# A change to a kernel

A Trainium2 kernel in raw Bass. Each change is traced through the code before it is run; then its result is given, and at the end why.

## The inputs

From the reference program:

~~~python
kernel_name = 'mk_seq_preln_d1_jaxref_r8_c86fb0'
~~~

The reference program's inputs, by name, type and shape:

~~~text
L0_attn_x: float32 [2, 1024, 512]
L0_attn_w_q: float32 [512, 512]
L0_attn_w_k: float32 [512, 128]
L0_attn_w_v: float32 [512, 128]
L0_attn_w_o: float32 [512, 512]
L0_ffn_gate_w: float32 [1376, 512]
L0_ffn_up_w: float32 [1376, 512]
L0_ffn_down_w: float32 [512, 1376]
L0_ffn_gate_a: float32 [16, 512]
L0_ffn_gate_b: float32 [1376, 16]
L0_ffn_up_a: float32 [16, 512]
L0_ffn_up_b: float32 [1376, 16]
L0_ffn_down_a: float32 [16, 1376]
L0_ffn_down_b: float32 [512, 16]
~~~

## The kernel

This version passes the check below. Parts that the changes do not touch are left out, as marked.

~~~python
from contextlib import ExitStack
import concourse.bass as bass
from concourse import mybir
ALU = mybir.AluOpType
ACT = mybir.ActivationFunctionType
F32 = mybir.dt.float32
F32R = mybir.dt.float32r
BF16 = mybir.dt.bfloat16
AX_X = mybir.AxisListType.X
P = 128
BATCH, SEQ, D = 2, 1024, 512
HEADS, KV_HEADS = 32, 8
HD = D // HEADS
KVD = HD * KV_HEADS
FH = 1376
# ... lines 16 to 18 left out
DT = D // P
CHUNK = 512
CHUNKS = BATCH * SEQ // CHUNK
CT = CHUNK // P
HT = -(-FH // P)
GU = DT * FH
WCOLS = 2 * GU + HT * D
PAIRS = BATCH * HEADS // 2
KT = SEQ // P
STEPS = PAIRS * KT
# ... lines 29 to 34 stand in the diff
STD_STEP = 30
T_STEP = 5
PARTS = 3
Q_PARTS = (0, 0, 1, 0, 1, 2)
K_PARTS = (0, 1, 0, 2, 1, 0)
QROWS = HD * len(Q_PARTS)
KROWS = QROWS + PARTS
SBANK = (4, 5, 6, 4)
PVBANK = 7
PIECE = WCOLS // PAIRS
LORA_A_COLS = 2 * D + HT * P
LORA_B_COLS = 2 * FH + D
EVENTS = PAIRS * (MAXUNITS + 1)
def events_before(i, r):
    units = 2 * (r + LEAD)
    if isinstance(i, int) and i == TURNS - 1:
        units = min(units, TURN * 2)
    return units + max(0, r // KT + 1 + (r % KT > T_STEP))
def build(nc, x, w_q, w_k, w_v, w_o, w_ffn, lora_a, lora_b, qs, ks, os_, rs, x2s, out):
    ctx = ExitStack()
    with ctx:
        def sem(name):
            return ctx.enter_context(nc.semaphore(name))
# ... lines 58 to 60 left out
        cursor = [base]
        def region(start):
            cursor[0] = start
        def at(name, shape, dt):
            size = 1
            for n in shape[1:]:
                size *= n
            nbytes = size * (2 if dt == BF16 else 4)
            t = nc.alloc_sbuf_tensor_at(name, shape, dt, offset=cursor[0])
            cursor[0] += -(-nbytes // 32) * 32
            return t
# ... lines 72 to 74 left out
        R2 = cursor[0]
        w_hi = at("w_hi", [P, WCOLS], F32R)
        R3 = cursor[0]
        region(R1)
        w_sum = at("w_sum", [P, WCOLS], F32)
        region(R1)
        w_raw = at("w_raw", [P, DT, 2 * D + 2 * KVD], F32)
        la_raw = at("la_raw", [P, LORA_A_COLS], F32)
        lb_raw = at("lb_raw", [P, LORA_B_COLS], F32)
# ... lines 84 to 91 stand in the diff
        assert cursor[0] <= R3
        region(R3)
        wo_hi = at("wo_hi", [P, DT, D], F32R)
        wo_lo = at("wo_lo", [P, DT, D], F32R)
# ... lines 96 to 102 left out
        sums = at("sums", [P, 8 * 2 * CHUNK // P], F32)
        R4 = cursor[0]
        v_all = at("v_all", [P, BATCH * KV_HEADS * KT * HD], F32)
        RQ = cursor[0]
        qaug = [at(f"qaug{i}", [P, 2, SEQ], BF16) for i in range(2)]
        kaug = [at("kaug0", [P, SEQ], BF16)]
        v_cur = [at("v_cur0", [P, KT, 32], F32)]
        stage = [at(f"stage{i}", [P, PIECE], F32) for i in range(2)]
        cursor[0] = R4 + 4 * (2 * DT * CHUNK + CT * D)
        qaug += [at(f"qaug{i}", [P, 2, SEQ], BF16) for i in range(2, 4)]
        kaug += [at("kaug1", [P, SEQ], BF16)]
        v_cur += [at("v_cur1", [P, KT, 32], F32)]
# ... lines 115 to 120 stand in the diff
        mparts = [at(f"mparts{i}", [P, P], BF16) for i in range(2)]
        mturned = [at(f"mturned{i}", [PARTS * MAXUNITS, P], BF16) for i in range(2)]
        region(RP)
# ... lines 124 to 130 stand in the diff
        region(R4)
        oh = at("oh", [P, DT, CHUNK], F32R)
        ol = at("ol", [P, DT, CHUNK], F32R)
        xz = at("xz", [P, CT, D], F32)
        z2h = at("z2h", [P, DT, CHUNK], F32R)
        z2l = at("z2l", [P, DT, CHUNK], F32R)
        act = [at(f"act{i}", [P, CHUNK], F32) for i in range(2)]
        hh = [at(f"hh{i}", [P, CHUNK], F32R) for i in range(2)]
        hl = [at(f"hl{i}", [P, CHUNK], F32R) for i in range(2)]
        x2 = [at(f"x2_{i}", [P, D], F32) for i in range(CT)]
        psum = ctx.enter_context(nc.psum_tensor("psum", [P, 8 * 512], F32))
        bank = [psum[:, 512 * i:512 * (i + 1)] for i in range(8)]
# ... lines 143 to 148 stand in the diff
        s_ones = sem("ones_set")
        s_whi = sem("proj_weights_hi")
        s_wlo = sem("proj_weights_lo")
        s_wo = sem("wo_split")
        s_la = sem("lora_split")
        s_st = sem("ln_stats")
        s_mv = sem("ln_mean_var")
        s_sd = sem("ln_std")
# ... lines 157 to 159 left out
        s_zh = sem("z_hi")
        s_zl = sem("z_lo")
        s_proj = sem("projected")
        s_q1 = sem("part1")
        s_res = sem("part1_rest")
        s_q2 = sem("part2")
        s_q3 = sem("part3")
        s_vev = sem("v_kept")
        s_qst = [sem(f"qk_stored{i}") for i in range(2)]
        s_lp = sem("lora_product")
        s_lev = [sem("lora_kept_act"), sem("lora_kept_dve")]
# ... lines 171 to 179 left out
        s_mred = sem("max_reduced")
        s_pp = sem("max_split_steps")
# ... lines 182 to 214 left out
        lora_tiles = []
        for which in range(2):
            for d in range(DT):
                for c0 in range(0, FH, 512):
                    n = min(512, FH - c0)
                    lora_tiles.append((which * D + d * P, which * FH + c0, n, which * GU + d * FH + c0))
        for h in range(HT):
            lora_tiles.append((2 * D + h * P, 2 * FH, D, 2 * GU + h * D))
# ... lines 223 to 226 left out
        def down_w(w, h, n):
            return w[0:n, 2 * GU + h * D:2 * GU + (h + 1) * D]
# ... lines 229 to 231 left out
            + [("G", 8, 0), ("G", 9, 1), ("G", 10, 0), ("T", 0, 1), ("T", 1, 0)]
        LAST_USES = [u for u in USES if u[0] == "G"]
        PER = len(USES)
# ... lines 235 to 240 stand in the diff
        def hidden_read(engine, c, h):
            if h == 0:
                if not isinstance(c, int) or c > 0:
# ... lines 244 to 247 left out
        def _(sp):
            def load_x(c, j):
                if c:
                    sp.wait_ge(s_z, CT * (c - 1) + j + 1)
                t = CT * c + j
                sp.dma_start(xin[:, j, :], x[t * P:(t + 1) * P, :]).then_inc(s_x[j], 16)
            for j in range(CT):
                load_x(0, j)
            sp.dma_start(w_raw[:, :, 0:D], w_q.rearrange("(t p) n -> p t n", p=P)).then_inc(s_w, 16)
# ... lines 257 to 278 stand in the diff
                    sp.dma_start(qaug[r % 4][HD * s:HD * (s + 1), :, :],
                                 qs[part, bass.ds(row, 2 * HD), :].rearrange("(h d) n -> d h n", d=HD))\
                      .then_inc(s_q[r % 4], 16)
            def load_k(i, r):
                row = (2 * i + r) * HD
# ... lines 284 to 289 stand in the diff
            def place_max(i, r):
                last = isinstance(i, int) and 4 * i + r == PAIRS - 1
                sp.wait_ge(s_mred, EVENTS if last else 68 * i + 17 * r + 21)
                for part in range(PARTS):
                    sp.dma_start(qaug[r % 4][QROWS + part:QROWS + part + 1, :, :],
                                 mturned[r % 2][MAXUNITS * part:MAXUNITS * (part + 1), :])\
                      .then_inc(s_mrow[r % 2], 16)
            def store_o(i, r):
                sp.wait_ge(s_ev, 4 * i + r + 1)
# ... lines 299 to 307 stand in the diff
            place_max(0, 0)
            sum_rows = os_.rearrange("(r k) n -> r k n", k=32)
            o_rows = os_.rearrange("(g h r) n -> g h r n", h=2, r=32)
# ... lines 311 to 320 left out
            def load_o(c):
# ... lines 322 to 326 left out
                for kk in range(DT):
                    g = b * HEADS + kk * 8
                    sp.dma_start(o_in[:, kk, :], o_rows[g:g + 8, h, 0:HD, :]).then_inc(s_oc[kk], 16)
                    sp.dma_start(den[:, kk, :], inv_rows[g:g + 8, h:h + 1, :].broadcast_to((8, HD, CHUNK)))\
                      .then_inc(s_oc[kk], 16)
            def load_xz(c):
                if c:
                    sp.wait_ge(s_full, use_index(c - 1, 0))
                sp.dma_start(xz[:, :, :], x[c * CHUNK:(c + 1) * CHUNK, :].rearrange("(j p) n -> p j n", p=P))\
# ... lines 336 to 339 left out
            def turn(i, last):
                first = isinstance(i, int) and i == 0
                for r in range(4):
# ... lines 343 to 347 left out
                    if not last:
                        sp.wait_ge(s_score, 4 * KT * (4 * i + r + 1))
                        load_q(i, r + 4)
                        if r % 2:
                            load_k(i, r // 2 + 2)
# ... lines 353 to 357 left out
                    if r == 3 and not first:
# ... lines 359 to 363 left out
                    if r == 0 and not first:
                        load_sums(i - 1)
                    if r == 2 and not first:
                        store_inverted(i - 1)
            turn(0, False)
            with sp.Fori(1, TURNS - 1) as i:
# ... lines 370 to 374 left out
            def load_x2(c):
                if c == 0:
                    sp.wait_ge(s_x2st, 16)
                for j in range(CT):
                    if c:
                        sp.wait_ge(s_out[j], 16 * c)
                    sp.dma_start(x2[j][:, :], x2s[c, :, j * D:(j + 1) * D]).then_inc(s_x2l[j], 16)
            for c in range(CHUNKS):
                load_x2(c)
                if c + 1 < CHUNKS:
# ... lines 385 to 391 left out
                    t = CT * c + j
                    sp.dma_start(out[t * P:(t + 1) * P, :], x2[j][:, :]).then_inc(s_out[j], 16)
            for j in range(CT):
# ... lines 395 to 402 stand in the diff
            pool.wait_ge(s_const, 3)
# ... lines 404 to 414 stand in the diff
                step = 4 * n
                parts = [mparts[par][:, MAXUNITS * k:MAXUNITS * (k + 1)] for k in range(PARTS)]
                if not isinstance(i, int) or n > 0:
                    pool.wait_ge(s_wadd, n)
                if not isinstance(i, int) or n > 1:
# ... lines 420 to 422 left out
                pool.tensor_tensor(parts[0], negmax[par][:, :], ones[:, :], ALU.mult).then_inc(s_pp, 1)
                pool.wait_ge(s_pp, step + 1)
                pool.tensor_tensor(mres[:, 0, :], negmax[par][:, :], parts[0], ALU.subtract).then_inc(s_pp, 1)
                pool.wait_ge(s_pp, step + 2)
                pool.tensor_tensor(parts[1], mres[:, 0, :], ones[:, :], ALU.mult).then_inc(s_pp, 1)
                pool.wait_ge(s_pp, step + 3)
                pool.tensor_tensor(mres[:, 1, :], mres[:, 0, :], parts[1], ALU.subtract).then_inc(s_pp, 1)
                pool.wait_ge(s_pp, step + 4)
                pool.tensor_tensor(parts[2], mres[:, 1, :], ones[:, :], ALU.mult).then_inc(s_split, 1)
            def place_v(i, r):
                if not isinstance(i, int) or i > 0 or r >= 2:
                    pool.wait_ge(s_pv, 2 * KT * (2 * i + r - 1))
                pool.tensor_copy(v_cur[r % 2][:, :, 0:HD],
                                 v_all[:, bass.ds((2 * i + r) * KT * HD, KT * HD)]
                                 .rearrange("p (k d) -> p k d", d=HD)).then_inc(s_v, 1)
            def add_lora(n, par, staged):
                cols = bass.ds(n * PIECE, PIECE)
                pool.wait_ge(s_stage[par], staged)
                pool.tensor_tensor(w_sum[:, cols], w_sum[:, cols], stage[par][:, :], ALU.add)\
                    .then_inc(s_wadd, 1)
            def high_weights(n):
                cols = bass.ds(n * PIECE, PIECE)
                pool.tensor_copy(w_hi[:, cols], w_sum[:, cols]).then_inc(s_wh, 1)
            def low_weights(n):
                cols = bass.ds(n * PIECE, PIECE)
                pool.tensor_tensor(w_lo[:, cols], w_sum[:, cols], w_hi[:, cols], ALU.subtract)\
                    .then_inc(s_wl, 1)
            def prepare_pieces(i, r):
                n = 4 * i + r
                add_lora(n, r % 2, 16 * (2 * i + r // 2 + 1))
                if not isinstance(i, int) or n >= 1:
                    high_weights(n - 1)
# ... lines 455 to 466 stand in the diff
            turn(0)
            with pool.Fori(1, TURNS) as i:
                turn(i)
# ... lines 470 to 475 left out
            def norm_o(c):
                for kk in range(DT):
# ... lines 478 to 480 left out
                    pool.tensor_tensor(ol[:, kk, :], o_in[:, kk, :], oh[:, kk, :], ALU.subtract).then_inc(s_ol, 1)
            with pool.Fori(1, CHUNKS) as c:
                norm_o(c)
        @block.scalar
        def _(a):
# ... lines 486 to 503 stand in the diff
                    if n >= 2:
                        done = 3 * c + m // 2 if m % 2 == 0 else 2 * c + m // 2
                        if done:
                            a.wait_ge(s_qst[m % 2], 16 * done)
# ... lines 508 to 513 stand in the diff
                a.activation(kept[:, b, :, CT * h:CT * (h + 1), :],
                             bank[5].rearrange("p (t k d) -> p k t d", t=CT, k=KV_HEADS), ACT.Copy)\
                    .then_inc(s_vev, 1)
# ... lines 517 to 526 stand in the diff
                if s == 0 and r >= 2:
                    a.wait_ge(s_pv, t - 1)
                a.activation(probs[(r % 2) * 4 + s][:, :], bank[SBANK[s]], ACT.Exp, scale=SCALE)\
                    .then_inc(s_exp, 1)
            def keep_o(i, r):
                a.wait_ge(s_pv, KT * (4 * i + r + 1))
                if not isinstance(i, int) or 2 * i + r // 2 > 0:
                    a.wait_ge(s_od[r % 2], 16 * (2 * i + r // 2))
                a.activation(o_raw[r % 2][:, :], bank[PVBANK], ACT.Copy).then_inc(s_ev, 1)
            def step(i, r):
                for s in range(4):
                    exp_tile(i, r, s)
                    if s == 1 and r % KT == 1 and r >= KT:
                        keep_o(i, r // KT - 1)
            for r in range(TURN + 2):
                step(0, r)
            with a.Fori(1, TURNS - 1) as i:
                for r in range(2, TURN + 2):
                    step(i, r)
            for r in range(2, TURN):
                step(TURNS - 1, r)
                if r == STD_STEP:
                    std_of(0, s_sd2, s_mv2)
            def high_o(c, kk):
                n = DT * c + kk
                a.wait_ge(s_on, n + 1)
                a.activation(oh[:, kk, :], o_in[:, kk, :], ACT.Copy).then_inc(s_oh, 1)
            def turned(c, part, k, i):
                a.wait_ge(s_full, k + 1)
                for q in range(2):
                    a.activation(z2h[:, 2 * part + q, :], slot(i, q), ACT.Copy).then_inc(s_zh2, 1)
            def gate(c, h, k, i):
                n = HT * c + h
                rows = rows_of(h)
                a.wait_ge(s_full, k + 1)
                if not (isinstance(c, int) and c == 0 and h < 2):
                    a.wait_ge(s_hl, n if h == 0 else n - 1)
                a.activation(act[h % 2][0:rows, :], slot(i, 0)[0:rows, :], ACT.Silu).then_inc(s_silu, 1)
                a.wait_ge(s_free, k + 1)
                hidden_read(a, c, h)
                a.activation(hh[h % 2][0:rows, :], act[h % 2][0:rows, :], ACT.Copy).then_inc(s_hh, 1)
# ... lines 568 to 570 left out
            def chunk(c, last):
                k = 0
                for what, n, i in (LAST_USES if last else USES):
                    at_k = use_index(c, k)
                    if what == "G":
# ... lines 576 to 578 left out
                        if not last and n == 9:
                            std_of(c + 1, s_sd2, s_mv2)
# ... lines 581 to 584 left out
            with a.Fori(1, CHUNKS - 1) as c:
                chunk(c, False)
            chunk(CHUNKS - 1, True)
        @block.vector
        def _(v):
            def stats_of(j, src, loaded, count, stat):
                v.wait_ge(loaded, count)
                v.bn_stats(stats[:, j, :], src[:, j, :]).then_inc(stat, 1)
            def rstd_of(c, stds, rstds):
# ... lines 594 to 652 stand in the diff
                    u = 2 * (r + LEAD) + q
                    pair, unit = u // MAXUNITS, u % MAXUNITS
                    if unit == 0 and (pair >= 2 or not isinstance(i, int) or i > 0):
                        v.wait_ge(s_split, 4 * i + pair - 1)
                    v.wait_ge(s_max, 68 * i + e + q + 1)
                    v.tensor_reduce(negmax[pair % 2][:, unit:unit + 1], maxslot[(e + q) % 2], AX_X, ALU.max,
                                    negate=True).then_inc(s_mred, 1)
                if turned:
                    e += units
                    pair = r // KT + 1
                    v.wait_ge(s_max, 68 * i + e + 1)
                    if not isinstance(i, int) or 2 * i + pair // 2 > 0:
                        v.wait_ge(s_mrow[pair % 2], 16 * PARTS * (2 * i + pair // 2))
# ... lines 666 to 678 stand in the diff
                    if r == INVERT_STEP:
                        invert(i - 1)
            for r in range(TURN):
                max_step(TURNS - 1, r, units_in(TURNS - 1, r), r % KT == T_STEP and r < TURN - KT)
                if r == INVERT_STEP:
                    invert(TURNS - 2)
            for kk in range(DT):
# ... lines 686 to 690 left out
                v.tensor_tensor(ol[:, kk, :], o_in[:, kk, :], oh[:, kk, :], ALU.subtract).then_inc(s_ol, 1)
# ... lines 692 to 708 left out
            def norm2(c):
                rstd_of(c, s_sd2, s_rs2)
                v.wait_ge(s_x2st, 16 * (c + 1))
                for j in range(CT):
                    v.tensor_scalar(xz[:, j, :], xz[:, j, :], mv[:, j, 0:1], rstd[:, j:j + 1],
                                    ALU.subtract, ALU.mult).then_inc(s_z2, 1)
            def low_turned(c, part, i):
                for q in range(2):
                    v.wait_ge(s_zh2, DT * c + 2 * part + q + 1)
                    v.tensor_tensor(z2l[:, 2 * part + q, :], slot(i, q), z2h[:, 2 * part + q, :],
                                    ALU.subtract).then_inc((s_zl2, s_free)[q], 1)
            def hidden(c, h, k, i, means):
                n = HT * c + h
                rows = rows_of(h)
# ... lines 723 to 725 left out
                v.tensor_tensor(act[h % 2][0:rows, :], slot(i, 1)[0:rows, :], act[h % 2][0:rows, :],
# ... lines 727 to 731 left out
                v.tensor_tensor(hl[h % 2][0:rows, :], act[h % 2][0:rows, :], hh[h % 2][0:rows, :],
                                ALU.subtract).then_inc(s_hl, 1)
            def add_out(c):
                for j in range(CT):
                    v.wait_ge(s_accr, CT * c + j + 1)
                    v.wait_ge(s_x2l[j], 16 * (c + 1))
                    v.tensor_tensor(x2[j][:, :], bank[j], x2[j][:, :], ALU.add).then_inc(s_acc, 1)
# ... lines 739 to 762 left out
            with v.Fori(1, CHUNKS - 1) as c:
                chunk(c, False)
            chunk(CHUNKS - 1, True)
        @block.tensor
        def _(pe):
            def product(dst, lhs, rhs, first, last):
                n = len(lhs)
                for t, ((lh, ll), (rh, rl)) in enumerate(zip(lhs, rhs)):
                    pe.matmul(dst, lh, rh, start=first and t == 0, stop=False)
                    pe.matmul(dst, ll, rh, start=False, stop=False)
                    ins = pe.matmul(dst, lh, rl, start=False, stop=last and t == n - 1)
                return ins
            def turn_rows(c):
                if not isinstance(c, int) or c > 0:
                    pe.wait_ge(s_zl, DT * c)
                for j in range(CT):
                    pe.wait_ge(s_z, CT * c + j + 1)
                    for d in range(DT):
                        ins = pe.transpose(bank[d][:, j * P:(j + 1) * P], z[:, j, d * P:(d + 1) * P],
# ... lines 782 to 827 stand in the diff
                pair, unit = u // MAXUNITS, u % MAXUNITS
                if unit == 0 and half == 0:
                    pe.wait_ge(s_q[pair % 4], 16 * 6 * (i + pair // 4 + 1))
                    if pair % 2 == 0:
                        pe.wait_ge(s_k[pair // 2 % 2], 16 * 6 * (i + pair // 4 + 1))
                if half == 0 and (not isinstance(i, int) or 68 * i + e >= 2):
                    pe.wait_ge(s_mred, 68 * i + e - 1)
                head, qt = unit // KT, unit % KT
                ins = pe.matmul(maxslot[e % 2][:, half * 512:(half + 1) * 512],
                                qaug[pair % 4][0:QROWS, head, qt * P:(qt + 1) * P],
                                kaug[pair // 2 % 2][0:QROWS, half * 512:(half + 1) * 512],
                                start=True, stop=True)
                if half:
                    ins.then_inc(s_max, 1)
            def turn_max(i, r, units):
                e = events_before(i, r) + units
                pair = r // KT + 1
                pe.wait_ge(s_split, 4 * i + pair + 1)
# ... lines 846 to 851 stand in the diff
                if kt == 0 and s == 0:
                    pe.wait_ge(s_mrow[pair % 2], 16 * PARTS * (2 * i + pair // 2 + 1))
                if s == 3:
                    pe.wait_ge(s_exp, 4 * t + 1)
                elif not isinstance(i, int) or t > 0:
                    pe.wait_ge(s_exp, 4 * t - (0, 2, 1)[s])
                head, half = s // 2, s % 2
                pe.matmul(bank[SBANK[s]], kaug[pair // 2 % 2][0:KROWS, kt * P:(kt + 1) * P],
                          qaug[pair % 4][0:KROWS, head, half * CHUNK:(half + 1) * CHUNK],
                          start=True, stop=True).then_inc(s_score, 1)
            def pv(i, r):
                t = TURN * i + r
                pair, kt = r // KT, r % KT
                pe.wait_ge(s_exp, 4 * t + 4)
                if kt == 0:
                    if not isinstance(i, int) or 4 * i + pair > 0:
                        pe.wait_ge(s_ev, 4 * i + pair)
                    pe.wait_ge(s_v, 2 * i + pair // 2 + 1)
                for s in range(4):
                    ins = pe.matmul(bank[PVBANK][32 * s:32 * s + 32, :], v_cur[pair // 2 % 2][:, kt, :],
                                    probs[(r % 2) * 4 + s][:, :], start=kt == 0, stop=kt == KT - 1,
                                    skip_group_check=True)
                ins.then_inc(s_pv, 1)
            def step(i, r, with_pv=True, units=2, turned=True):
                for s in range(4):
                    score(i, r, s)
                    if units:
                        max_unit(i, r, s // 2, s % 2)
                if with_pv:
# ... lines 881 to 895 stand in the diff
                for r in range(1, TURN + 1):
                    step(i, r)
            def free_wait(c, k):
                pe.wait_ge(s_free, use_index(c, 0) if k == 0 else use_index(c, k) - 1)
            def out_project(c, part, i):
                pe.wait_ge(s_ol, DT * (c + 1))
                for q in range(2):
                    rows = slice((2 * part + q) * P, (2 * part + q + 1) * P)
                    ins = product(slot(i, q), [(oh[:, d, rows], ol[:, d, rows]) for d in range(DT)],
                                  [(wo_hi[:, d, :], wo_lo[:, d, :]) for d in range(DT)], True, True)
                ins.then_inc(s_full, 1)
            def turn_rows2(c, part, i):
                pe.wait_ge(s_z2, CT * (c + 1))
                for q in range(2):
                    for j in range(CT):
                        d = 2 * part + q
                        ins = pe.transpose(slot(i, q)[:, j * P:(j + 1) * P], xz[:, j, d * P:(d + 1) * P],
                                           ident[:, :])
                ins.then_inc(s_full, 1)
            def gate_up(c, h, i):
                n = rows_of(h)
                for q, cols in enumerate((gate_w, up_w)):
                    ins = product(slot(i, q)[0:n, :], [(cols(w_hi, d, h, n), cols(w_lo, d, h, n)) for d in range(DT)],
                                  [(z2h[:, d, :], z2l[:, d, :]) for d in range(DT)], True, True)
                ins.then_inc(s_full, 1)
            def down(c, h):
                n = rows_of(h)
                pe.wait_ge(s_hl, HT * c + h + 1)
                if h == 0 and (not isinstance(c, int) or c > 0):
                    pe.wait_ge(s_acc, CT * c)
                for j in range(CT):
                    rows = slice(j * P, (j + 1) * P)
                    ins = product(bank[j], [(hh[h % 2][0:n, rows], hl[h % 2][0:n, rows])],
                                  [(down_w(w_hi, h, n), down_w(w_lo, h, n))], h == 0, h == HT - 1)
                    if h == HT - 1:
                        ins.then_inc(s_accr, 1)
                    elif j == CT - 1:
                        ins.then_inc(s_down, 1)
            for r in range(1, TURN):
                step(TURNS - 1, r, units=2 if r < TURN - LEAD else 0, turned=r < TURN - KT)
                if r == O_STEPS[0]:
                    pe.wait_ge(s_mred, EVENTS)
                    pe.wait_ge(s_wo, 2)
# ... lines 939 to 944 left out
            pv(TURNS - 1, TURN - 1)
# ... lines 946 to 964 left out
            with pe.Fori(1, CHUNKS - 1) as c:
                chunk(c, False)
            chunk(CHUNKS - 1, True)
def kernel(**inputs):
# ... lines 969 to 979 left out
    arrays = {
        "x": a["x"].reshape(BATCH * SEQ, D),
        "w_q": a["w_q"], "w_k": a["w_k"], "w_v": a["w_v"], "w_o": a["w_o"],
# ... lines 983 to 990 left out
    args += [
        nc.dram_tensor("q_parts", (PARTS, BATCH * D, SEQ), BF16).ap(),
        nc.dram_tensor("k_parts", (PARTS, BATCH * KVD, SEQ), BF16).ap(),
        nc.dram_tensor("o_sums", (PAIRS * P, CHUNK), F32).ap(),
        nc.dram_tensor("inverted_sums", (PAIRS * 4, CHUNK), F32).ap(),
        nc.dram_tensor("x_plus_attention", (CHUNKS, P, CT * D), F32).ap(),
        nc.dram_tensor("out", (BATCH * SEQ, D), F32, kind="ExternalOutput").ap(),
# ... lines 998 to 1001 left out
~~~

## The check

Each version is built for the chip and then run in the instruction-level simulator with its race detector on. The run must end, and the outputs must be finite and agree with the reference within bounds. A version can fail by a data race, a semaphore race, a deadlock, NaN or inf, wrong values, a read of memory that it has not written, or a refusal by the build. The simulator fills memory that was never written with NaN and refuses most reads of bytes that still belong to an earlier tile. The race detector takes semaphore waits and drains, with what follows from them, as order. Queue order serves between TensorE's matmuls and transposes, except in the row-tile case below; on another engine it does not order a compute instruction's write after an earlier compute instruction's read, whatever the distance. It also counts as data races, when nothing orders them, two engines on one PSUM bank and 32-partition quadrant, reads included; two matmuls from different row tiles of one tiling mode into one bank and quadrant; and two Pool instructions in which different Q7 cores both read or both write the same 16 partitions, the cores being counted from each operand's start partition. A wait on an engine's compute instruction covers its earlier compute instructions. Most reads of SBUF or PSUM bytes last written under another tensor's name are refused, padding included.

## Change 1, to the kernel above

~~~diff
--- before.py
+++ after.py
@@ -29,6 +29,7 @@
 TURN = 4 * KT
 TURNS = STEPS // TURN
 MAXUNITS = 2 * KT
+TURN_BEHIND = 2
 LEAD = 12
 INVERT_STEP = 20
 O_STEPS = (24, 26)
@@ -84,8 +85,8 @@
         region(R2)
         xin = at("xin", [P, CT, D], F32)
         z = at("z", [P, CT, D], F32)
-        zh = at("zh", [P, DT, CHUNK], F32R)
-        zl = at("zl", [P, DT, CHUNK], F32R)
+        zh = [at("zh0", [P, DT, CHUNK], F32R)]
+        zl = [at("zl0", [P, DT, CHUNK], F32R)]
         qp = [at(f"qp{i}", [P, PARTS, CHUNK], BF16) for i in range(2)]
         wp_hi = at("wp_hi", [P, DT, D + 2 * KVD], F32R)
         wp_lo = at("wp_lo", [P, DT, D + 2 * KVD], F32R)
@@ -115,6 +116,7 @@
         RP = cursor[0]
         probs = [at(f"probs{i}", [P, CHUNK], F32) for i in range(8)]
         o_raw = [at(f"o_raw{i}", [P, CHUNK], F32) for i in range(2)]
+        cursor[0] = max(cursor[0], RP + 4 * (LORA_A_COLS + LORA_B_COLS))
         negmax = [at(f"negmax{i}", [P, MAXUNITS], F32) for i in range(2)]
         mres = at("mres", [P, 2, MAXUNITS], F32)
         ones = at("ones", [P, MAXUNITS], F32)
@@ -124,7 +126,11 @@
         la = at("la", [P, LORA_A_COLS], F32R)
         lb = at("lb", [P, LORA_B_COLS], F32R)
         region(RQ)
+        zh += [at("zh1", [P, DT, CHUNK], F32R)]
+        cursor[0] += 2 * SEQ + 4 * KT * 32
+        zl += [at("zl1", [P, DT, CHUNK], F32R)]
         res = [at(f"res{i}", [P, CHUNK], F32) for i in range(2)]
+        assert cursor[0] <= RQ + 4 * (DT * CHUNK + CT * D) + 4 * SEQ * 2
         region(R4)
         den = at("den", [P, DT, CHUNK], F32)
         o_in = at("o_in", [P, DT, CHUNK], F32)
@@ -143,6 +149,7 @@
         maxslot = [psum[:, 0:1024], psum[:, 1024:2048]]
         s_x = [sem(f"x_loaded{j}") for j in range(CT)]
         s_w = sem("proj_weights_loaded")
+        s_wor = sem("wo_loaded")
         s_lora = sem("lora_loaded")
         s_zero = sem("lora_zeroed")
         s_const = sem("constants_set")
@@ -235,6 +242,20 @@
         AHEAD = 4
         def use_index(c, k):
             return AHEAD + PER * c + k
+        def lora_bank(n):
+            return 4 + n % 4
+        def lora_kept(n):
+            k = 3 * (n // 4) + n % 4 + 1
+            return (s_lev[1], n // 4 + 1) if n % 4 == 3 else (s_lev[0], k)
+        LORA_TILES = len(lora_tiles)
+        LORA_KEPT = [sum(n % 4 != 3 for n in range(LORA_TILES)), LORA_TILES // 4]
+        BESIDE_PROJECT = range(-LEAD, -LEAD + 4)
+        BESIDE_V = range(-LEAD + 4, -LEAD + 8)
+        BESIDE_LORA = range(-LEAD + 8, 0)
+        GROUP = -(-LORA_TILES // len(BESIDE_LORA))
+        def lora_group(r):
+            first = GROUP * (r - BESIDE_LORA[0])
+            return range(first, min(LORA_TILES, first + GROUP))
         def slot(i, part):
             return bank[4 + 2 * i + part]
         block = ctx.enter_context(nc.Block())
@@ -257,22 +278,14 @@
             sp.dma_start(w_raw[:, :, D:D + KVD], w_k.rearrange("(t p) n -> p t n", p=P)).then_inc(s_w, 16)
             sp.dma_start(w_raw[:, :, D + KVD:D + 2 * KVD],
                          w_v.rearrange("(t p) n -> p t n", p=P)).then_inc(s_w, 16)
+            for j in range(CT):
+                load_x(1, j)
             sp.dma_start(w_raw[:, :, D + 2 * KVD:2 * D + 2 * KVD],
-                         w_o.rearrange("(t p) n -> p t n", p=P)).then_inc(s_w, 16)
+                         w_o.rearrange("(t p) n -> p t n", p=P)).then_inc(s_wor, 16)
             sp.wait_ge(s_zero, 2)
             for quad in range(4):
                 sp.dma_start(la_raw[32 * quad:32 * quad + RANK, :], lora_a).then_inc(s_lora, 16)
                 sp.dma_start(lb_raw[32 * quad:32 * quad + RANK, :], lora_b).then_inc(s_lora, 16)
-            for c in range(CHUNKS):
-                if c + 1 < CHUNKS:
-                    for j in range(CT):
-                        load_x(c + 1, j)
-                b, h = c // 2, c % 2
-                for m in range(5):
-                    sp.wait_ge(s_q3, 5 * c + m + 1)
-                    dst = (qs[:, b * D + m * P:b * D + (m + 1) * P, h * CHUNK:(h + 1) * CHUNK] if m < 4
-                           else ks[:, b * KVD:(b + 1) * KVD, h * CHUNK:(h + 1) * CHUNK])
-                    sp.dma_start(dst.rearrange("t p n -> p t n"), qp[m % 2][:, :, :]).then_inc(s_qst[m % 2], 16)
             def load_q(i, r):
                 row = (4 * i + r) * 2 * HD
                 for s, part in enumerate(Q_PARTS):
@@ -284,6 +297,25 @@
                 for s, part in enumerate(K_PARTS):
                     sp.dma_start(kaug[r % 2][HD * s:HD * (s + 1), :], ks[part, bass.ds(row, HD), :])\
                       .then_inc(s_k[r % 2], 16)
+            for j in range(CT):
+                load_x(2, j)
+            for c in range(CHUNKS):
+                b, h = c // 2, c % 2
+                if c == CHUNKS - 1:
+                    sp.wait_ge(s_qst[0], 16 * 3 * c)
+                    sp.wait_ge(s_qst[1], 16 * 2 * c)
+                    sp.wait_ge(s_proj, 6 * c)
+                    load_k(0, 0)
+                    for r in range(2):
+                        load_q(0, r)
+                for m in range(5):
+                    sp.wait_ge(s_q3, 5 * c + m + 1)
+                    dst = (qs[:, b * D + m * P:b * D + (m + 1) * P, h * CHUNK:(h + 1) * CHUNK] if m < 4
+                           else ks[:, b * KVD:(b + 1) * KVD, h * CHUNK:(h + 1) * CHUNK])
+                    sp.dma_start(dst.rearrange("t p n -> p t n"), qp[m % 2][:, :, :]).then_inc(s_qst[m % 2], 16)
+                    if m == 3 and c + 3 < CHUNKS:
+                        for j in range(CT):
+                            load_x(c + 3, j)
             def load_piece(i, r):
                 sp.dma_start(stage[r % 2][:, :], w_ffn[:, bass.ds((4 * i + r) * PIECE, PIECE)])\
                   .then_inc(s_stage[r % 2], 16)
@@ -299,9 +331,8 @@
                 sp.dma_start(os_[bass.ds((4 * i + r) * P, P), :], o_raw[r % 2][:, :]).then_inc(s_od[r % 2], 16)
             sp.wait_ge(s_qst[0], 16 * 3 * CHUNKS)
             sp.wait_ge(s_qst[1], 16 * 2 * CHUNKS)
-            for r in range(2):
-                load_k(0, r)
-            for r in range(4):
+            load_k(0, 1)
+            for r in range(2, 4):
                 load_q(0, r)
             for r in range(2):
                 load_piece(0, r)
@@ -395,8 +426,6 @@
                 sp.wait_ge(s_out[j], 16 * CHUNKS)
         @block.gpsimd
         def _(pool):
-            pool.memset(la_raw[:, :], 0.0).then_inc(s_zero, 1)
-            pool.memset(lb_raw[:, :], 0.0).then_inc(s_zero, 1)
             pool.memset(ident[:, :], 0.0).then_inc(s_const, 1)
             pool.memset(ident_b[:, :], 0.0).then_inc(s_const, 1)
             pool.memset(eps[:, :], EPS).then_inc(s_const, 1)
@@ -404,11 +433,20 @@
             for t in (ident, ident_b):
                 pool.affine_select(out=t[:, :], in_=t[:, :], compare_op=ALU.not_equal, fill=1.0, base=0,
                                    pattern=[[-1, P]], channel_multiplier=1).then_inc(s_const, 1)
-            pool.wait_ge(s_w, 64)
+            pool.memset(la_raw[:, :], 0.0).then_inc(s_zero, 1)
+            pool.memset(lb_raw[:, :], 0.0).then_inc(s_zero, 1)
+            pool.wait_ge(s_wor, 16)
             wo_raw = w_raw[:, :, D + 2 * KVD:2 * D + 2 * KVD]
             pool.tensor_scalar(wo_hi[:, :, :], wo_raw, 1.0, None, ALU.mult).then_inc(s_wo, 1)
             pool.wait_ge(s_wo, 1)
             pool.tensor_tensor(wo_lo[:, :, :], wo_raw, wo_hi[:, :, :], ALU.subtract).then_inc(s_wo, 1)
+            pool.wait_ge(s_lora, 16 * 8)
+            pool.tensor_copy(la[:, :], la_raw[:, :]).then_inc(s_la, 1)
+            pool.tensor_copy(lb[:, :], lb_raw[:, :]).then_inc(s_la, 1)
+            for n, (t, raw, q0, q1) in enumerate(((la, la_raw, 2, 4), (lb, lb_raw, 1, 2), (lb, lb_raw, 3, 4))):
+                rows = slice(32 * q0, 32 * q1)
+                pool.wait_ge(s_la, n + 2)
+                pool.tensor_tensor(t[rows, :], raw[rows, :], t[rows, :], ALU.subtract).then_inc(s_la, 1)
             def split_max(i, r):
                 par = r % 2
                 n = 4 * i + r
@@ -455,12 +493,13 @@
                 if not isinstance(i, int) or n >= 2:
                     low_weights(n - 2)
             pool.wait_ge(s_ones, 7)
-            pool.wait_ge(s_vev, CHUNKS)
-            pool.wait_ge(s_lev[0], (len(lora_tiles) + 1) // 2)
-            pool.wait_ge(s_lev[1], len(lora_tiles) // 2)
             def turn(i):
                 for r in range(4):
                     split_max(i, r)
+                    if isinstance(i, int) and i == 0 and r == 0:
+                        pool.wait_ge(s_vev, CHUNKS)
+                        pool.wait_ge(s_lev[0], LORA_KEPT[0])
+                        pool.wait_ge(s_lev[1], LORA_KEPT[1])
                     if r % 2 == 0:
                         place_v(i, r // 2)
                     prepare_pieces(i, r)
@@ -486,18 +525,17 @@
             def std_of(c, stds, count):
                 a.wait_ge(count, CT * (c + 1))
                 a.activation(std[:, :], mv[:, :, 1], ACT.Sqrt, bias=eps[:, 0:1]).then_inc(stds, 1)
-            a.wait_ge(s_w, 64)
-            a.activation(wp_hi[:, :, :], w_raw[:, :, 0:D + 2 * KVD], ACT.Copy).then_inc(s_whi, 1)
             a.wait_ge(s_const, 3)
             std_of(0, s_sd, s_mv)
-            for c in range(CHUNKS):
+            a.wait_ge(s_w, 48)
+            a.activation(wp_hi[:, :, :], w_raw[:, :, 0:D + 2 * KVD], ACT.Copy).then_inc(s_whi, 1)
+            def high_rows(c):
                 for d in range(DT):
                     a.wait_ge(s_tr, DT * c + d + 1)
-                    if c and d == 0:
-                        a.wait_ge(s_proj, 6 * c)
-                    a.activation(zh[:, d, :], bank[d], ACT.Copy).then_inc(s_zh, 1)
-                if c + 1 < CHUNKS:
-                    std_of(c + 1, s_sd, s_mv)
+                    a.activation(zh[(c + 1) % 2][:, d, :], bank[d], ACT.Copy).then_inc(s_zh, 1)
+            high_rows(0)
+            std_of(1, s_sd, s_mv)
+            for c in range(CHUNKS):
                 for m in range(5):
                     n = 5 * c + m
                     a.wait_ge(s_proj, 6 * c + m + 1)
@@ -508,6 +546,10 @@
                     a.activation(qp[m % 2][:, 0, :], bank[(4, 5, 6, 7, 4)[m]], ACT.Copy).then_inc(s_q1, 1)
                     a.wait_ge(s_res, n + 1)
                     a.activation(qp[m % 2][:, 1, :], res[n % 2][:, :], ACT.Copy).then_inc(s_q2, 1)
+                    if m == TURN_BEHIND and c + 1 < CHUNKS:
+                        high_rows(c + 1)
+                        if c + 2 < CHUNKS:
+                            std_of(c + 2, s_sd, s_mv)
                 a.wait_ge(s_proj, 6 * c + 6)
                 b, h = c // 2, c % 2
                 kept = v_all[:, :].rearrange("p (b k t d) -> p b k t d", b=BATCH, k=KV_HEADS, t=KT)
@@ -517,10 +559,12 @@
             a.wait_ge(s_wo, 2)
             a.wait_ge(s_wlo, 1)
             a.wait_ge(s_la, 5)
-            for n in range(0, len(lora_tiles), 2):
-                _, _, cols, at0 = lora_tiles[n]
-                a.wait_ge(s_lp, n + 1)
-                a.activation(w_sum[:, at0:at0 + cols], bank[n % 8][:, 0:cols], ACT.Copy).then_inc(s_lev[0], 1)
+            for n in range(LORA_TILES):
+                if n % 4 != 3:
+                    _, _, cols, at0 = lora_tiles[n]
+                    a.wait_ge(s_lp, n + 1)
+                    a.activation(w_sum[:, at0:at0 + cols], bank[lora_bank(n)][:, 0:cols], ACT.Copy)\
+                        .then_inc(s_lev[0], 1)
             def exp_tile(i, r, s):
                 t = TURN * i + r
                 a.wait_ge(s_score, 4 * t + s + 1)
@@ -594,59 +638,24 @@
                 v.wait_ge(stds, c + 1)
                 v.reciprocal(rstd[:, :], std[:, :]).then_inc(rstds, 1)
                 v.wait_ge(rstds, c + 1)
-            def norm(c):
+            def mean_var(c):
                 for j in range(CT):
                     stats_of(j, xin, s_x[j], 16 * (c + 1), s_st)
                 v.wait_ge(s_st, CT * (c + 1))
                 for j in range(CT):
                     v.bn_aggr(mv[:, j, :], stats[:, j, :]).then_inc(s_mv, 1)
+            def norm(c):
                 rstd_of(c, s_sd, s_rs)
                 if c:
                     v.wait_ge(s_tr, DT * c)
                 for j in range(CT):
                     v.tensor_scalar(z[:, j, :], xin[:, j, :], mv[:, j, 0:1], rstd[:, j:j + 1],
                                     ALU.subtract, ALU.mult).then_inc(s_z, 1)
-            for i in range(2):
-                v.memset(kaug[i][QROWS:KROWS, :], 1.0).then_inc(s_ones, 1)
-                v.memset(v_cur[i][:, :, :], 1.0).then_inc(s_ones, 1)
-            norm(0)
-            v.wait_ge(s_whi, 1)
-            v.tensor_tensor(wp_lo[:, :, :], w_raw[:, :, 0:D + 2 * KVD], wp_hi[:, :, :], ALU.subtract)\
-                .then_inc(s_wlo, 1)
-            for c in range(CHUNKS):
+            def low_rows(c):
                 for d in range(DT):
                     v.wait_ge(s_zh, DT * c + d + 1)
-                    v.tensor_tensor(zl[:, d, :], bank[d], zh[:, d, :], ALU.subtract).then_inc(s_zl, 1)
-                if c == 0:
-                    v.wait_ge(s_lora, 16 * 8)
-                    v.tensor_copy(la[:, :], la_raw[:, :]).then_inc(s_la, 1)
-                    v.tensor_copy(lb[:, :], lb_raw[:, :]).then_inc(s_la, 1)
-                    v.wait_ge(s_la, 2)
-                    for t, raw, q0, q1 in ((la, la_raw, 2, 4), (lb, lb_raw, 1, 2), (lb, lb_raw, 3, 4)):
-                        rows = slice(32 * q0, 32 * q1)
-                        v.tensor_tensor(t[rows, :], raw[rows, :], t[rows, :], ALU.subtract).then_inc(s_la, 1)
-                if c + 1 < CHUNKS:
-                    norm(c + 1)
-                for m in range(5):
-                    n = 5 * c + m
-                    v.wait_ge(s_q1, n + 1)
-                    if n >= 2:
-                        v.wait_ge(s_q2, n - 1)
-                        v.wait_ge(s_q3, n - 1)
-                    v.tensor_tensor(res[n % 2][:, :], bank[(4, 5, 6, 7, 4)[m]], qp[m % 2][:, 0, :], ALU.subtract)\
-                        .then_inc(s_res, 1)
-                    v.wait_ge(s_q2, n + 1)
-                    v.tensor_tensor(qp[m % 2][:, 2, :], res[n % 2][:, :], qp[m % 2][:, 1, :], ALU.subtract)\
-                        .then_inc(s_q3, 1)
-            v.wait_ge(s_wo, 2)
-            for n in range(1, len(lora_tiles), 2):
-                _, _, cols, at0 = lora_tiles[n]
-                v.wait_ge(s_lp, n + 1)
-                v.tensor_copy(w_sum[:, at0:at0 + cols], bank[n % 8][:, 0:cols]).then_inc(s_lev[1], 1)
-            v.wait_ge(s_lp, len(lora_tiles))
-            for i in range(2):
-                v.memset(mparts[i][:, :], 0.0).then_inc(s_ones, 1)
-            v.memset(ones[:, :], 1.0).then_inc(s_ones, 1)
+                    v.tensor_tensor(zl[(c + 1) % 2][:, d, :], bank[d], zh[(c + 1) % 2][:, d, :], ALU.subtract)\
+                        .then_inc(s_zl, 1)
             def max_step(i, r, units, turned):
                 e = events_before(i, r)
                 for q in range(units):
@@ -666,13 +675,58 @@
                     v.tensor_copy(mturned[pair % 2][:, :],
                                   maxslot[e % 2][0:PARTS * MAXUNITS, 0:P // 2].bitcast(BF16))\
                         .then_inc(s_mred, 1)
+            mean_var(0)
+            for i in range(2):
+                v.memset(kaug[i][QROWS:KROWS, :], 1.0).then_inc(s_ones, 1)
+                v.memset(v_cur[i][:, :, :], 1.0).then_inc(s_ones, 1)
+                v.memset(mparts[i][:, :], 0.0).then_inc(s_ones, 1)
+            v.memset(ones[:, :], 1.0).then_inc(s_ones, 1)
+            norm(0)
+            v.wait_ge(s_whi, 1)
+            v.tensor_tensor(wp_lo[:, :, :], w_raw[:, :, 0:D + 2 * KVD], wp_hi[:, :, :], ALU.subtract)\
+                .then_inc(s_wlo, 1)
+            low_rows(0)
+            mean_var(1)
+            norm(1)
+            for c in range(CHUNKS):
+                for m in range(5):
+                    n = 5 * c + m
+                    v.wait_ge(s_q1, n + 1)
+                    if n >= 2:
+                        v.wait_ge(s_q2, n - 1)
+                        v.wait_ge(s_q3, n - 1)
+                    v.tensor_tensor(res[n % 2][:, :], bank[(4, 5, 6, 7, 4)[m]], qp[m % 2][:, 0, :], ALU.subtract)\
+                        .then_inc(s_res, 1)
+                    v.wait_ge(s_q2, n + 1)
+                    v.tensor_tensor(qp[m % 2][:, 2, :], res[n % 2][:, :], qp[m % 2][:, 1, :], ALU.subtract)\
+                        .then_inc(s_q3, 1)
+                    if m == 1 and c + 2 < CHUNKS:
+                        mean_var(c + 2)
+                    if m == TURN_BEHIND and c + 1 < CHUNKS:
+                        low_rows(c + 1)
+                        if c + 2 < CHUNKS:
+                            norm(c + 2)
+                    if m and c == CHUNKS - 1:
+                        max_step(0, BESIDE_PROJECT[m - 1], 2, False)
+            for r in BESIDE_V:
+                max_step(0, r, 2, False)
+            v.wait_ge(s_wo, 2)
+            v.wait_ge(s_la, 5)
+            for r in BESIDE_LORA:
+                max_step(0, r, 2, r % KT == T_STEP)
+                for n in lora_group(r):
+                    if n % 4 == 3:
+                        _, _, cols, at0 = lora_tiles[n]
+                        v.wait_ge(s_lp, n + 1)
+                        v.tensor_copy(w_sum[:, at0:at0 + cols], bank[lora_bank(n)][:, 0:cols])\
+                            .then_inc(s_lev[1], 1)
             def units_in(i, r):
                 return 2 if i < TURNS - 1 or r < TURN - LEAD else 0
             def invert(i):
                 v.wait_ge(s_sum, 16 * (i + 1))
                 v.reciprocal(sums[:, :], sums[:, :]).then_inc(s_inv, 1)
-            for r in range(-LEAD, TURN):
-                max_step(0, r, 2, r % KT == T_STEP and r > -KT)
+            for r in range(TURN):
+                max_step(0, r, 2, r % KT == T_STEP)
             with v.Fori(1, TURNS - 1) as i:
                 for r in range(TURN):
                     max_step(i, r, 2, r % KT == T_STEP)
@@ -782,46 +836,6 @@
                                            ident[:, :])
                         if j == CT - 1:
                             ins.then_inc(s_tr, 1)
-            def project(c):
-                first = isinstance(c, int) and c == 0
-                pe.wait_ge(s_zl, DT * (c + 1))
-                for m in range(5):
-                    if m == 0 and not first:
-                        pe.wait_ge(s_res, 5 * c)
-                    if m == 1 and not first:
-                        pe.wait_ge(s_vev, c)
-                    if m in (2, 3) and not first:
-                        pe.wait_ge(s_res, 5 * c - 4 + m)
-                    if m == 4:
-                        pe.wait_ge(s_res, 5 * c + 1)
-                    w = slice(m * P, (m + 1) * P)
-                    product(bank[(4, 5, 6, 7, 4)[m]],
-                            [(wp_hi[:, d, w], wp_lo[:, d, w]) for d in range(DT)],
-                            [(zh[:, d, :], zl[:, d, :]) for d in range(DT)], True, True).then_inc(s_proj, 1)
-                pe.wait_ge(s_res, 5 * c + 2)
-                w = slice(D + KVD, D + 2 * KVD)
-                for j in range(CT):
-                    rows = slice(j * P, (j + 1) * P)
-                    ins = product(bank[5][:, rows],
-                                  [(zh[:, d, rows], zl[:, d, rows]) for d in range(DT)],
-                                  [(wp_hi[:, d, w], wp_lo[:, d, w]) for d in range(DT)], True, True)
-                ins.then_inc(s_proj, 1)
-            pe.wait_ge(s_const, 5)
-            turn_rows(0)
-            pe.wait_ge(s_wlo, 1)
-            project(0)
-            with pe.Fori(1, CHUNKS) as c:
-                turn_rows(c)
-                project(c)
-            pe.wait_ge(s_la, 5)
-            pe.wait_ge(s_zl, DT * CHUNKS)
-            pe.wait_ge(s_res, 5 * CHUNKS)
-            pe.wait_ge(s_vev, CHUNKS)
-            for n, (acol, bcol, cols, _) in enumerate(lora_tiles):
-                if n >= 8:
-                    pe.wait_ge(s_lev[n % 2], (n - 8) // 2 + 1)
-                pe.matmul(bank[n % 8][:, 0:cols], la[:, acol:acol + P], lb[:, bcol:bcol + cols],
-                          start=True, stop=True).then_inc(s_lp, 1)
             def max_unit(i, r, q, half):
                 e = events_before(i, r) + q
                 u = 2 * (r + LEAD) + q
@@ -846,6 +860,61 @@
                 pe.wait_ge(s_mred, 68 * i + e - 1)
                 pe.transpose(maxslot[e % 2][:, 0:P // 2].bitcast(BF16),
                              mparts[pair % 2][:, :], ident_b[:, :]).then_inc(s_max, 1)
+            def max_units(r):
+                for q in range(2):
+                    for half in range(2):
+                        max_unit(0, r, q, half)
+            def project(c):
+                hi, lo = zh[(c + 1) % 2], zl[(c + 1) % 2]
+                pe.wait_ge(s_zl, DT * (c + 1))
+                for m in range(5):
+                    if m == 0 and c:
+                        pe.wait_ge(s_res, 5 * c)
+                    if m == 1 and c:
+                        pe.wait_ge(s_vev, c)
+                    if m in (2, 3) and c:
+                        pe.wait_ge(s_res, 5 * c - 4 + m)
+                    if m == 4:
+                        pe.wait_ge(s_res, 5 * c + 1)
+                    w = slice(m * P, (m + 1) * P)
+                    product(bank[(4, 5, 6, 7, 4)[m]],
+                            [(wp_hi[:, d, w], wp_lo[:, d, w]) for d in range(DT)],
+                            [(hi[:, d, :], lo[:, d, :]) for d in range(DT)], True, True).then_inc(s_proj, 1)
+                    if m == TURN_BEHIND and c + 1 < CHUNKS:
+                        turn_rows(c + 1)
+                    if m and c == CHUNKS - 1:
+                        max_units(BESIDE_PROJECT[m - 1])
+                pe.wait_ge(s_res, 5 * c + 2)
+                w = slice(D + KVD, D + 2 * KVD)
+                for j in range(CT):
+                    rows = slice(j * P, (j + 1) * P)
+                    ins = product(bank[5][:, rows],
+                                  [(hi[:, d, rows], lo[:, d, rows]) for d in range(DT)],
+                                  [(wp_hi[:, d, w], wp_lo[:, d, w]) for d in range(DT)], True, True)
+                    if j == CT - 1:
+                        ins.then_inc(s_proj, 1)
+                    if c == CHUNKS - 1:
+                        max_units(BESIDE_V[j])
+            pe.wait_ge(s_const, 5)
+            turn_rows(0)
+            pe.wait_ge(s_wlo, 1)
+            for c in range(CHUNKS):
+                project(c)
+            pe.wait_ge(s_la, 5)
+            pe.wait_ge(s_ones, 7)
+            for r in BESIDE_LORA:
+                max_units(r)
+                if r % KT == T_STEP:
+                    turn_max(0, r, 2)
+                if r == BESIDE_LORA[0]:
+                    pe.wait_ge(s_res, 5 * CHUNKS)
+                    pe.wait_ge(s_vev, CHUNKS)
+                for n in lora_group(r):
+                    acol, bcol, cols, _ = lora_tiles[n]
+                    if n >= 4:
+                        pe.wait_ge(*lora_kept(n - 4))
+                    pe.matmul(bank[lora_bank(n)][:, 0:cols], la[:, acol:acol + P], lb[:, bcol:bcol + cols],
+                              start=True, stop=True).then_inc(s_lp, 1)
             def score(i, r, s):
                 t = TURN * i + r
                 pair, kt = r // KT, r % KT
@@ -881,15 +950,8 @@
                     pv(i, r - 1)
                 if r % KT == T_STEP and turned:
                     turn_max(i, r, units)
-            pe.wait_ge(s_lev[0], (len(lora_tiles) + 1) // 2)
-            pe.wait_ge(s_lev[1], len(lora_tiles) // 2)
-            pe.wait_ge(s_ones, 4)
-            for r in range(-LEAD, 0):
-                for q in range(2):
-                    for half in range(2):
-                        max_unit(0, r, q, half)
-                if r % KT == T_STEP and r > -KT:
-                    turn_max(0, r, 2)
+            for i in range(2):
+                pe.wait_ge(s_lev[i], LORA_KEPT[i])
             for r in range(TURN + 1):
                 step(0, r, with_pv=r > 0)
             with pe.Fori(1, TURNS - 1) as i:
~~~

### Trace

1. Hunks in order.
- `TURN_BEHIND = 2`.
- `zh`, `zl` become lists; `zh0`, `zl0` stay in R2.
- The cursor before `negmax` is raised past `la`/`lb`.
- `zh1`, a gap, `zl1`, `res` in RQ, with an assert.
- New `s_wor`.
- LoRA tiles go to banks 4..7; `lora_kept`, the `BESIDE_*` ranges, `GROUP`.
- SP: `load_x(1)` earlier, `w_o` on `s_wor`; the store loop moves down; `load_k(0, 0)` and `load_q(0, 0..1)` at c = 3.
- SP tail: `load_k(0, 1)`, `load_q(0, 2..3)`.
- Pool: takes over the `la`/`lb` split (`s_la`); the `s_vev`/`s_lev` waits move behind the first `split_max`.
- ACT: `s_w` 48, `high_rows`, `std_of` ahead, LoRA copies for n % 4 != 3.
- DVE: `mean_var` split from `norm`, memsets early, `low_rows`, early `max_step`, LoRA copies for n % 4 == 3.
- PE: `project` unrolled, `turn_rows` inside it, early `max_units`, LoRA groups, final waits.

2. RQ layout, in bytes from RQ. qaug0 0..4096, qaug1 ..8192, kaug0 ..10240, v_cur0 ..11264, stage0/1 (PIECE = 16640/32 = 520 floats, 2080 B each) ..15424. New: zh1 0..8192, gap 3072, zl1 11264..19456, res 19456..23552. RQ = R4 + 8192 and qaug2 starts at R4 + 24576 = RQ + 16384, so qaug2 is 16384..20480, qaug3 ..24576, kaug1 from 24576. The assert bound is 16384 + 8192 = 24576 and holds. zh1 aliases qaug0/1; zl1 aliases stage and qaug2; res aliases qaug2/3; kaug0 and v_cur0 fall in the gap.

3. zh1/zl1 serve chunks 0 and 2. Can `load_q(0, 0..1)` overwrite zh1 under its readers? `sp.wait_ge(s_proj, 6 * c)` = 18 covers project(2); low_rows(2) precedes the DVE ops behind `s_q3` 15, already waited on. The rows loaded are batch 0, stored in chunks 0 and 1, covered by `s_qst` 144 and 96. Each `s_qst` store is waited on by ACT before the next on that slot. qaug2/3 and stage load after `s_qst` 192/128, which follow `s_q3` 20 and so every use of res and zl1. `load_piece` and qaug2 are ordered.

4. high_rows lost `a.wait_ge(s_proj, 6 * c)`. high_rows(c+1) writes `zh[c % 2]`, last read by project(c−1). `s_tr` comes from turn_rows(c+1), issued after project(c−1) on PE, and a wait covers earlier PE instructions. low_rows(c−1), the DVE reader, is covered by `pe.wait_ge(s_zl, DT * (c+1))` before that turn. Banks 0..3: ACT reads, then DVE after `s_zh`.

5. Statistics. `mean_var(c+2)` rewrites `stats` and `mv` on DVE after DVE and ACT reads. For c = 0: mean_var(1) follows low_rows(0), whose `s_zh` wait chains through `s_tr` to `s_z` 4, covering norm(0), bn_aggr(0) and std_of(0). mean_var(2) at c = 0, m = 1 must follow norm(1)'s reads of `mv`. At m = 1, n = 1, DVE has waited `s_q2` 2, which comes from ACT after `s_res` 2, a DVE instruction later than norm(1): covered. mean_var(3) likewise, through `s_res` 7 after norm(2). `std_of(c+2)` rewrites `std`, read by reciprocal(c+1), covered by `s_mv` of mean_var(c+2). For `rstd`, the `s_sd` wait chains through `s_mv`. `z` keeps `s_tr`.

6. x loads and cycles. load_x(1) waits `s_z` 1..4, which need only x(0) and the constants; the Pool memsets need no wait. load_x(2) needs norm(1), which needs `s_whi` (`s_w` 48, three DMAs, all issued), turn_rows(0) and std_of(1). `sp.wait_ge(s_zero, 2)` is met before Pool waits `s_wor`. load_x(3) after store (0,3) waits `s_z` 9..12: norm(2) at c = 0, m = 2, needing std_of(2) after high_rows(1), `s_tr` 8, turn_rows(1), `s_z` 8. None of these needs a later store. Each xin load follows consumption of the previous count, so `s_x` is unambiguous.

7. Early max units on banks 0..3 (`maxslot`). The first comes at c = 3, m = 1, after `pe.wait_ge(s_zl, 16)`, so all reads of the transposes are done. It waits `s_q[0]` and `s_k[0]` 96; SP needs only chunk 2 results for those. It reads rows 0:QROWS = 0:96, all DMA-written; the memset on kaug is rows 96:99. DVE order: res/q3(3,m), then max_step. PE's unit e waits `s_mred` e−1, whose reduce follows res(3,m−1), needing only earlier projections. project m = 4 waits `s_res` 16, and V waits `s_res` 17; both precede max_step(−12) or come with m = 1. max_units(−9), events 6 and 7, wait `s_mred` 5 and 6 from m = 3. No cycle forms.

8. Events. events_before(0, r): r = −12..−9 gives r // 8 = −2, extra max(0, −1 or 0); for r = −10, r % 8 = 6 > 5 gives 0. The dropped `r > -KT` guard matters for r = −11 (−11 % 8 = 5), but that step passes `False` on DVE and `max_units` has no turn. r = −3 turns once. Counts are unchanged. Pair 1 starts at r = −4 and waits `s_q[1]`, loaded early.

9. negmax, mparts, ones now lie beyond la/lb (11168 floats... corrected: 2432 + 3264 = 5696 floats, 22784 B). probs plus o_raw take 20480 B, so the shift is 2304 B; the total cannot be formed. `pool.wait_ge(s_ones, 7)` and `pe.wait_ge(s_ones, 7)` match seven memsets. `split_max(0, 0)`'s wait on `s_mred` is in lines left out.

10. Pool LoRA split. Copies make `s_la` 2; waits n + 2 = 2, 3, 4 serialise the three subtractions, which start at partitions 64, 32, 96 and so use cores counted from those starts. The la copy, the lb copy and the `wo_lo` subtraction run without waits on one another but start at partition 0 with the same core map and different tensors. The first subtraction waits for both copies. The last subtraction meets the first `split_max` instruction; PE's and DVE's early max steps do not wait `s_la` 5 before r = −5's reduce, so the order rests on the tensors being disjoint, with partitions 96..111 written by core 0 in one and core 6 in the other. Does anything order them? Lines 420 to 422 are left out; for n = 0 the printed guards skip their waits. Event 16 (`s_mred` for unit 15, r = −5) precedes `v.wait_ge(s_la, 5)`. However, `high_rows`-era ACT and PE never wait `s_la` earlier either. Under the check's rule on different Q7 cores writing the same 16 partitions, this pair is possible as a race. Whether that rule needs overlapping bytes, the Trainium skill does not say; its Pool warning concerns reading partitions another core wrote. The risk stays open and is not certain.

11. LoRA tiles: 24 + 11 = 35, GROUP 9, LORA_KEPT = [27, 8]. Tile n waits lora_kept(n−4): n = 4 gives lev0 1, n = 7 lev1 1, n = 8 gives k = 4, the fourth ACT copy (0, 1, 2, 4). Banks 4..7 are freed by `s_res` 20 and `s_vev` 4. DVE at r = −4 copies tiles 3 and 7 after its reduces; PE waits only `s_mred` of earlier steps. turn_max waits `s_split` 1, which no longer sits behind `s_lev`. w_sum overwrites w_raw, la_raw: DVE has `s_wo`, `s_la`, and `s_lp` chains through PE's `s_wlo`. probs over la follow `s_score`, after all LoRA matmuls.

12. Weighing. No certain fault appears in steps 2 to 9 or 11. The riskiest new access is `load_q(0, 0..1)` over zh1, closed by `sp.wait_ge(s_proj, 6 * c)`. The open possibility is the Pool pair of step 10, on disjoint bytes. The forecast is a pass, with a Pool data race next.

Verdict before the run: it passes the check (chance of passing: 57 in 100).

### Result

The version failed with a data race.

~~~text
RaceCondition: Serialization hazard (Pool instruction with Q7 core 0 reading SBUF partitions 96-111 then Pool instruction with Q7 core 6 reading SBUF partitions 96-111): the earlier instruction is Pool instruction #19 and engine Pool is only synchronized with Pool instructions through #18 when the current instruction issues; two Q7 cores both reading, or both writing, the same 16 SBUF partitions at the same time can corrupt data and hang the Pool engine (seen on trn2 hardware). Make the Pool engine wait for the earlier instruction's completion before it issues the current one.
Earlier instruction:
I-783 :  PL TensorTensor wait:S[lora_split]>=4 out=[dt.float32r@lb_103_set+313344:[[3264, 32], [1, 3264]]] in=[dt.float32@lb_raw_54_set+313344:[[3264, 32], [1, 3264]], dt.float32r@lb_103_set+313344:[[3264, 32], [1, 3264]]] op=AluOpType.subtract  update:S[lora_split]++1
Current instruction:
I-786 :  PL TensorTensor wait:S[max_reduced]>=16 out=[dt.bfloat16@mparts0_98_set:[[128, 128], [1, 16]]] in=[dt.float32@negmax0_94_set:[[16, 128], [1, 16]], dt.float32@ones_97_set:[[16, 128], [1, 16]]] op=AluOpType.mult  update:S[max_split_steps]++1
~~~

## Trying a fix

Step 10 of the trace found this fault: Pool instruction #19, I-783, is its last LoRA subtraction on `lb`, and I-786 is the first multiply of `split_max(0, 0)`. Cores 0 and 6 both read partitions 96-111. Pool must wait for `s_la` 5 before that multiply.

~~~diff
--- before.py
+++ after.py
@@ -493,4 +493,5 @@
                 if not isinstance(i, int) or n >= 2:
                     low_weights(n - 2)
+            pool.wait_ge(s_la, 5)
             pool.wait_ge(s_ones, 7)
             def turn(i):
~~~

Two copies and three subtractions bring `s_la` to exactly 5, all issued before the new wait, so it ends and covers #19. The earlier subtractions already wait for their predecessors, and the printed Pool instructions afterwards start at partition 0. No memory or count changes. The remaining risk is a second race, in the early max steps or in the reused buffers, that this one hid. Chance of passing: 82 in 100.

The patched version passed the check.

The run confirms that the added `pool.wait_ge(s_la, 5)` removes the reported race and that no second fault fails the check; the patched version was not run on a chip. The patch cures the fault. It gives up only the overlap of the last LoRA subtraction with the first multiply of `split_max(0, 0)`. The split stays on Pool, and the early max steps stay.

## Why change 1 failed

The deciding rule comes from the check and the message: different Q7 cores both reading or both writing the same 16 partitions, with no condition on bytes. Before the change DVE did the split, and Pool waited on `s_lev` ahead of `split_max`, which lay behind `pe.wait_ge(s_la, 5)`.

The message reports that such a pair can corrupt data and hang the Pool engine, as seen on trn2 hardware.

The trace in hindsight. Step 10 named the exact pair, then doubted whether the rule needs overlapping bytes. The check's wording already decides this: it speaks of the same 16 partitions, not bytes. Step 12 then discounted the pair as "on disjoint bytes", an exemption that was assumed, and forecast a pass.

The printed code showed most of the gap. Pool's waits `n + 2` end at 4, and step 10 itself found that `s_mred` 16 precedes `v.wait_ge(s_la, 5)`. The multiply's own wait on `s_mred` stands in the left-out lines; the message prints it as `S[max_reduced]>=16`.

No step listed what the moved `s_vev`/`s_lev` waits had ordered. Step 11 treated the move only as freeing `s_split`, although `s_lev` would have carried `s_la` 5 to Pool.

Step 10 spoke of writes; the message reports the reads, and the rule covers both. The byte, bank and event counts of steps 2, 7 and 8 hold on recount, as does step 9's corrected 22784 B. Step 11's "PE waits only `s_mred` of earlier steps" misses `turn_max(0, -3, 2)`, which waits `s_mred` 19, the first unit of its own step. No cycle follows, since DVE reaches that reduce after its copies at r = −4, which need only matmuls that PE issued at r = −4. The patched version passed, so the check found no second fault behind this one.

To carry over. When compute work moves onto Pool, count the Q7 cores of each instruction from its operands' start partitions. Where different cores of two Pool instructions both read or both write the same 16 partitions, check that a wait orders the two, even on different tensors. When waits move behind an instruction, list what they used to order for it.
